# A change to a kernel

A Trainium2 kernel in raw Bass. Each change is traced through the code before it is run; then its result is given, and at the end why.

## The inputs

The reference program's inputs, by name, type and shape:

~~~text
x: float32 [2, 1024, 256]
ctx_1024: float32 [2, 154, 256]
g_xattn: float32 [4]
g_ffn: float32 [4]
L0_xattn_Wq: float32 [256, 256]
L0_xattn_Wk: float32 [256, 256]
L0_xattn_Wv: float32 [256, 256]
L0_xattn_gru_wih: float32 [768, 256]
L0_xattn_gru_whh: float32 [768, 256]
L0_xattn_gru_bih: float32 [768]
L0_xattn_gru_bhh: float32 [768]
L0_xattn_slot_norm_w: float32 [256]
L0_xattn_input_norm_w: float32 [256]
L0_ffn_packed_weight: int32 [16384]
L0_ffn_weight_scale: float32 [1]
L0_ffn_bias: float32 [256]
L1_xattn_wq: float32 [256, 256]
L1_xattn_bq: float32 [256]
L1_xattn_wk: float32 [256, 256]
L1_xattn_bk: float32 [256]
L1_xattn_wv: float32 [256, 256]
L1_xattn_bv: float32 [256]
L1_xattn_wo: float32 [256, 256]
L1_xattn_bo: float32 [256]
L1_ffn_weight: float32 [256, 256]
L1_ffn_aux_weight1: float32 [256, 256]
L1_ffn_aux_weight2: float32 [256, 256]
L1_ffn_bias: float32 [256]
L2_xattn_Wq: float32 [256, 256]
L2_xattn_bq: float32 [256]
L2_xattn_Wk: float32 [256, 256]
L2_xattn_bk: float32 [256]
L2_xattn_Wv: float32 [256, 256]
L2_xattn_bv: float32 [256]
L2_xattn_Wo: float32 [256, 256]
L2_xattn_bo: float32 [256]
L2_ffn_Wr: float32 [8, 256]
L2_ffn_br: float32 [8]
L2_ffn_W1: float32 [8, 1024, 256]
L2_ffn_b1: float32 [8, 1024]
L2_ffn_W2: float32 [8, 256, 1024]
L2_ffn_b2: float32 [8, 256]
L3_xattn_Wq: float32 [256, 256]
L3_xattn_bq: float32 [256]
L3_xattn_Wk: float32 [256, 256]
L3_xattn_bk: float32 [256]
L3_xattn_Wv: float32 [256, 256]
L3_xattn_bv: float32 [256]
L3_ffn_router_w: float32 [32, 256]
L3_ffn_router_bias: float32 [32]
L3_ffn_gate_w: float32 [32, 128, 256]
L3_ffn_up_w: float32 [32, 128, 256]
L3_ffn_down_w: float32 [32, 256, 128]
L3_ffn_sgate_w: float32 [512, 256]
L3_ffn_sup_w: float32 [512, 256]
L3_ffn_sdown_w: float32 [256, 512]
~~~

## The kernel

This version passes the check below. Parts that the changes do not touch are left out, as marked.

~~~python
from contextlib import ExitStack
import concourse.bass as bass
from concourse import mybir
F32 = mybir.dt.float32
BF16 = mybir.dt.bfloat16
I32 = mybir.dt.int32
U32 = mybir.dt.uint32
ALU = mybir.AluOpType
ACT = mybir.ActivationFunctionType
AX = mybir.AxisListType
P = 128
B, S, D, M = 2, 1024, 256, 154
C = D // P
T = B * S // P
GT = 4
GN = GT * P
G = T // GT
# ... lines 18 to 22 left out
E4, K4, F4 = 32, 4, 128
NT4 = K4 * T + E4
NQ = NT4 // 4
# ... lines 26 to 32 left out
class Chain:
    def __init__(self, eng, sem, per_turn=0, turn=0):
        self.eng, self.sem, self.n = eng, sem, 0
        self.base, self.per_turn = turn * per_turn, per_turn
# ... lines 37 to 43 left out
class Series:
    def __init__(self, sem, totals):
        self.sem, self.base, n = sem, {}, 0
        for stage, total in totals.items():
            self.base[stage] = n
            n += total
    def at(self, stage, n):
        return self.sem, self.base[stage] + n
def weight(ap):
    return ap.rearrange("(c p) n -> p c n", p=P)
def build(nc, d, out, last_stage):
    ctx = ExitStack()
    with ctx:
# ... lines 57 to 60 left out
        def series(name, totals):
            return Series(sem(name), totals)
        psum = ctx.enter_context(nc.psum_tensor("psum", [P, 8, 512], F32))
        bank = [psum[:, i] for i in range(8)]
        x_tok = sb("x_tok", [P, T, D])
# ... lines 66 to 69 left out
        arena = sb("arena", [P, 32768])
# ... lines 71 to 79 left out
        xnT = sb("xnT", [P, 2, C, GN])
# ... lines 81 to 146 left out
        side = sb("side", [P, 4608])
        wtri = side[:, 0:3 * C * D].rearrange("p (w c n) -> p w c n", w=3, c=C)
        wtri12 = side[:, 1536:2560].rearrange("p (w c n) -> p w c n", w=2, c=C)
        tri_out = side[:, 2560:4608].rearrange("p (u n) -> p u n", u=2)
# ... lines 151 to 161 left out
        gathered5 = side[:, 0:T * D].rearrange("p (k d) -> p k d", d=D)
# ... lines 163 to 176 left out
        GU = arena[:, 0:E4 * C * 2 * F4].rearrange("p (e c n) -> p e c n", e=E4, c=C)
        DOWN0 = E4 * C * 2 * F4
        DW = arena[:, DOWN0:DOWN0 + E4 * D].rearrange("p (e n) -> p e n", e=E4)
        TAIL = DOWN0 + E4 * D
        sgate = side[:, 0:C * FS].rearrange("p (c n) -> p c n", c=C)
        sup = side[:, C * FS:2 * C * FS].rearrange("p (c n) -> p c n", c=C)
        sdown = side[:, 2 * C * FS:2 * C * FS + FS // P * D].rearrange("p (h n) -> p h n", n=D)
# ... lines 184 to 190 stand in the diff
        qinT = xn_flat[:, 2048:4096].rearrange("p (u c n) -> p u c n", u=2, c=C)
        qout = xnT[:].rearrange("p u c n -> p (u c n)").rearrange("p (u n) -> p u n", u=2)
        qtanh = arena[:, 28672:29696].rearrange("p (u t n) -> p u t n", u=2, t=4)
        qhid = arena[:, 29696:30720].rearrange("p (u t n) -> p u t n", u=2, t=4)
        qhidT = arena[:, 30720:31744].rearrange("p (u n) -> p u n", u=2)
        gathered7 = arena[:, 0:T * K4 * D].rearrange("p (t k d) -> p t k d", t=T, k=K4)
        before = sb("before", [P, P], BF16)
# ... lines 198 to 202 left out
        route = {}
        for s_, E_, K_, NT_, region in ((5, E2, 1, NT2, xq[:].rearrange("p u n -> p (u n)").bitcast(F32)),
                                      (7, E4, K4, NT4, arena[:, TAIL:28672])):
# ... lines 206 to 210 left out
            route[s_] = dict(
# ... lines 212 to 217 left out
                any_hot=part(T * E_ // 2, BF16).rearrange("p (t e) -> p t e", t=T),
                earlier=part((T + 1) * E_ // 2, BF16).rearrange("p (t e) -> p t e", t=T + 1),
# ... lines 220 to 224 left out
                share=part(T * K_).rearrange("p (t k) -> p t k", k=K_) if K_ > 1 else None,
# ... lines 226 to 265 left out
        out_stored = sem("out_stored")
# ... lines 267 to 287 left out
        half_added = series("half_added", {s: G for s in (2, 4)})
# ... lines 289 to 298 left out
        logits_done, logits_read, hot_ready = (series(k, {s: G for s in (5, 7)}) for k in ("logits_done", "logits_read", "hot_ready"))
        earlier_ready = series("earlier_ready", {s: T for s in (5, 7)})
# ... lines 301 to 303 left out
        scattered = series("scattered", {5: 16 * T, 7: 16 * T * 4})
        in_loaded, stored = ([series(f"{k}{u}", {5: 8 * NT2, 7: 8 * NQ}) for u in range(2)] for k in ("in_loaded", "stored"))
        in_turned, inT_ready = (series(k, {5: NT2, 7: 2 * NQ}) for k in ("in_turned", "inT_ready"))
        hidden_done, out_done, out_ready = (series(k, {5: NT2, 7: NQ}) for k in ("hidden_done", "out_done", "out_ready"))
        hidden_turned = series("hidden_turned", {5: 2 * NT2, 7: NQ})
        hpre_copied, h_act = sem("hpre_copied"), sem("h_act")
        gathered5_in = [sem(f"gathered5_in{g}") for g in range(G)]
        (shares_shifted, shares_exp, shared_hid, shared_done, shared_added, shared_down, shared_tanh, qtanh_ready,
         qgate_ready, qhid_ready, qhidT_ready, w7_loaded) = (
            sem(k) for k in ("shares_shifted", "shares_exp", "shared_hid", "shared_done", "shared_added", "shared_down",
                             "shared_tanh", "qtanh_ready", "qgate_ready", "qhid_ready", "qhidT_ready", "w7_loaded"))
        ws_loaded = sem("ws_loaded")
# ... lines 316 to 321 left out
                             "rest_copied6", "pv_done6"))
        consts_made = sem("consts_made")
        gains_ready = sem("gains_ready")
        dve_step = sem("dve_step")
        xn_ready = series("xn_ready", {s: G for s in range(8)})
        turned = series("turned", {s: G * C for s in (0, 1, 3, 5, 6, 7)})
        xnT_ready = series("xnT_ready", {s: G * C for s in (0, 1, 3, 5, 6, 7)})
        h_ready = sem("h_ready")
        c_sq = sem("c_sq")
# ... lines 331 to 353 left out
        gate_done = {k: sem(f"gate_{k}_done") for k in ("hn", "r", "z", "xn")}
        gate_read = {k: sem(f"gate_{k}_read") for k in ("hn", "r", "z", "xn")}
        cand_ready = sem("cand_ready")
        slotsT_ready = sem("slotsT_ready")
        x_done = series("x_done", {s: G for s in range(8)})
        xs5 = nc.dram_tensor("xs5", (NT2 * P, D), F32, kind="Internal").ap()
        ys5 = nc.dram_tensor("ys5", (NT2 * P, D), F32, kind="Internal").ap()
        xs7 = nc.dram_tensor("xs7", (NT4 * P, D), F32, kind="Internal").ap()
        ys7 = nc.dram_tensor("ys7", (NT4 * P, D), F32, kind="Internal").ap()
        block = ctx.enter_context(nc.Block())
        def route_constants_gpsimd(pool):
# ... lines 365 to 374 left out
                               channel_multiplier=-1).then_inc(route_consts, 1)
# ... lines 376 to 382 stand in the diff
            pe.wait_ge(*wr_loaded)
# ... lines 384 to 395 left out
            pe.wait_ge(*earlier_ready.at(s, T))
            pe.wait_ge(*hot_ready.at(s, G))
            for n in range(T):
                dst = bank[4][:, n * E:(n + 1) * E]
                ins = pe.matmul(dst, before[:], r["any_hot"][:, n], start=True, stop=(n == 0))
                if n:
                    ins = pe.matmul(dst, ones_bf[:], r["earlier"][:, n], start=False, stop=True)
            ins.then_inc(ranks_done.sem, 1)
            pe.matmul(bank[5][0:E, 0:1], r["earlier"][:, T], ones_bf[:, 0:1], start=True, stop=True).then_inc(count_done.sem, 1)
# ... lines 405 to 411 left out
        def route_scalar(act, s):
            for g in range(G):
                if g >= 2 and s == 5:
                    act.wait_ge(*logits_done.at(s, g - 1))
                elif g >= 2:
                    act.wait_ge(*x_done.at(6, G))
                copy_turned(act, s, g, place(s, g))
        def route_vector(dve, ch, s, br):
# ... lines 420 to 422 left out
            for g in range(G):
# ... lines 424 to 441 left out
                ch.settle()
# ... lines 443 to 456 stand in the diff
            ch.step(dve.tensor_scalar(r["count_i"][0:E, 1:2], r["count_i"][0:E, 0:1], 7, None, ALU.arith_shift_right))
# ... lines 458 to 488 left out
        def scatter_gpsimd(pool, s, xs):
            r = route[s]
            pool.wait_ge(*slots_ready.at(s, 1))
            pool.wait_ge(zeroed, 2 * 16)
            for n in range(T):
                for k in range(r["K"]):
                    pool.indirect_dma_start(xs, bass.IndirectOffsetOnAxis(r["slot_i"][:, n, k:k + 1].bitcast(U32), 0),
                                            xn[:, n // GT, n % GT], None).then_inc(scattered.sem, 16)
        def shares_vector(dve, ch):
            r = route[7]
            top, share, total = r["top"][:, :, 0:K4], r["share"], r["total"]
            ch.step(dve.tensor_tensor(share, top, top[:, :, 0:1].broadcast_to([P, T, K4]), ALU.subtract))
            ch.settle()
            dve.tensor_copy(total[:, T:T + 1], gain(7)).then_inc(shares_shifted, 1)
            dve.wait_ge(shares_exp, 1)
            ch.step(dve.tensor_reduce(total[:, 0:T], share, AX.X, ALU.add))
            ch.settle()
            ch.step(dve.reciprocal(total[:, 0:T], total[:, 0:T]))
            ch.settle()
# ... lines 508 to 514 stand in the diff
                    pe.wait_ge(shared_hid, k - 1)
                for j, w in enumerate((sgate, sup)):
                    for c in range(C):
                        ins = pe.matmul(bank[2 * (k % 2) + j], w[:, c, h * P:(h + 1) * P], place(7, g)[:, c],
                                        start=(c == 0), stop=(c == C - 1))
                ins.then_inc(shared_done, 1)
            def down(g):
                pe.wait_ge(shared_hid, 4 * (g + 1))
                for t in range(GT):
                    if g and t % 2 == 0:
                        pe.wait_ge(shared_added, 2 * (g - 1) + t // 2 + 1)
                    for h in range(4):
                        ins = pe.matmul(bank[6 + t // 2][:, (t % 2) * D:(t % 2 + 1) * D], hshared[:, h, t * P:(t + 1) * P],
                                        sdown[:, h], start=(h == 0), stop=(h == 3))
                    if t % 2:
                        ins.then_inc(shared_down, 1)
# ... lines 531 to 555 stand in the diff
                if h == 0 and g:
                    dve.wait_ge(shared_down, 2 * g)
# ... lines 558 to 566 stand in the diff
                             ).then_inc(in_loaded[u].sem, 16)
            def store(q, u):
# ... lines 569 to 573 left out
            def step(q, u, first=False):
                sp.wait_ge(*in_turned.at(7, 2 * (q + 1)))
                load(q + 2, u)
                if not first:
                    sp.wait_ge(*out_ready.at(7, q))
# ... lines 579 to 581 left out
            with sp.Fori(1, NQ // 2 - 1) as j:
                step(2 * j, 0)
                step(2 * j + 1, 1)
            for q in range(NQ - 3, NQ):
                sp.wait_ge(*out_ready.at(7, q + 1))
                store(q, q % 2)
        def quads_tensor(pe):
# ... lines 589 to 612 left out
            def output(q, u, experts, first=False):
                if not first:
                    pe.wait_ge(*out_ready.at(7, q))
                pe.wait_ge(qhidT_ready, q + 1)
                for t, e in enumerate(experts):
                    ins = pe.matmul(bank[6 + t // 2][:, (t % 2) * D:(t % 2 + 1) * D], qhidT[:, u, t * P:(t + 1) * P],
                                    arena[:, bass.ds(e * D + DOWN0, D)], start=True, stop=True)
                ins.then_inc(out_done.sem, 1)
            def step(q, u, turn, first=False):
                now, ahead = experts_of(q), experts_of(q + 1)
                hidden(q + 1, 1 - u, ahead)
                turn_in(u, turn)
                output(q, u, now, first)
# ... lines 626 to 636 stand in the diff
                step(2 * j + 2, 0, j + 2)
            step(NQ - 3, 1, NQ // 2 - 1)
            hidden(NQ - 1, 1, experts_of(NQ - 1))
            output(NQ - 2, 0, experts_of(NQ - 2))
            turn_hidden(NQ - 1, 1)
            output(NQ - 1, 1, experts_of(NQ - 1))
# ... lines 643 to 665 left out
        def quads_vector(dve):
# ... lines 667 to 673 left out
            def copy_out(q, u):
                dve.wait_ge(*out_done.at(7, q + 1))
                dve.tensor_copy(qout[:, u], psum[:, 6:8].rearrange("p b n -> p (b n)")).then_inc(out_ready.sem, 1)
# ... lines 677 to 689 left out
            for u in range(2):
                dve.wait_ge(*stored[u].at(7, 16 * (NQ // 2 - 1)))
                copy_out(NQ - 2 + u, u)
        def gather7_gpsimd(pool):
            for u in range(2):
                pool.wait_ge(*stored[u].at(7, NQ // 2 * 16))
            for n in range(T):
                for k in range(K4):
                    pool.indirect_dma_start(gathered7[:, n, k], None, ys7,
                                            bass.IndirectOffsetOnAxis(route[7]["slot_i"][:, n, k:k + 1].bitcast(U32), 0)
                                            ).then_inc(gathered7_in[n // GT], 16)
        def combine7_vector(dve, ch):
            dve.wait_ge(shared_added, 2 * G)
            ch.settle()
            for g in range(G):
                dve.wait_ge(gathered7_in[g], 16 * GT * K4)
                for k in range(K4):
                    for n in range(g * GT, (g + 1) * GT):
                        ins = dve.scalar_tensor_tensor(x_tok[:, n], gathered7[:, n, k], route[7]["share"][:, n, k:k + 1],
                                                       x_tok[:, n], ALU.mult, ALU.add)
                        if k < K4 - 1:
                            ch.step(ins)
                    ch.settle()
                ins.then_inc(x_done.sem, 1)
        def expert_tiles_sync(sp):
            def load(i, u):
                sp.dma_start(xin[:, u], xs5[bass.ds(i * P, P), :]).then_inc(in_loaded[u].sem, 16)
            def store(i, u):
                sp.dma_start(ys5[bass.ds(i * P, P), :], yout[:, u]).then_inc(stored[u].sem, 16)
# ... lines 719 to 721 left out
            def step(q, u, first=False):
                sp.wait_ge(*in_turned.at(5, q + 1))
                load(q + 2, u)
                if not first:
                    sp.wait_ge(*out_ready.at(5, q))
# ... lines 727 to 732 left out
            for q in range(NT2 - 3, NT2):
                sp.wait_ge(*out_ready.at(5, q + 1))
# ... lines 735 to 811 left out
        def expert_tiles_vector(dve):
# ... lines 813 to 816 left out
            def copy_out(i, u):
                e = dve.value_load(ex[0:1, bass.ds(i, 1)], min_val=0, max_val=E2 - 1)
                dve.wait_ge(*out_done.at(5, i + 1))
                dve.tensor_tensor(yout[:, u], bank[6 + u][:, 0:D], b2row[:, bass.ds(e * D, D)], ALU.add).then_inc(out_ready.sem, 1)
# ... lines 821 to 841 left out
        def gather_gpsimd(pool):
            for u in range(2):
                pool.wait_ge(*stored[u].at(5, NT2 // 2 * 16))
            for n in range(T):
# ... lines 846 to 860 stand in the diff
            pe.wait_ge(*out_ready.at(5, NT2))
# ... lines 862 to 926 left out
        def single_tensor(pe):
            def scores(g):
                b = g // GB
                turn_group(pe, 6, g)
                pe.wait_ge(*xnT_ready.at(6, (g + 1) * C))
                if g == 0:
                    pe.wait_ge(ctx6_ready, 5)
                else:
                    pe.wait_ge(scores_read6, 2 * g)
                for t in range(GT):
                    for c in range(C):
                        ins = pe.matmul(bank[2 + t // 2][:, (t % 2) * M:(t % 2 + 1) * M], xnT[:, g % 2, c, t * P:(t + 1) * P],
                                        kq6[:, c, b * M:(b + 1) * M], start=(c == 0), stop=(c == C - 1))
                    if t % 2:
                        ins.then_inc(scored6, 1)
            pe.wait_ge(ctx6_ready, 2)
            scores(0)
            for g in range(G):
# ... lines 945 to 960 left out
                if g:
                    pe.wait_ge(*x_done.at(6, g))
# ... lines 963 to 968 left out
        def single_scalar(act):
# ... lines 970 to 974 left out
            for g in range(G):
# ... lines 976 to 979 left out
                for t in range(GT):
                    ins = act.activation(sc6[:, u, t], sc6[:, u, t], ACT.Exp, bias=col6[:, u, 1, t:t + 1], scale=D ** -0.5,
# ... lines 982 to 987 left out
        def single_vector(dve, ch):
            def scores(g):
                u, b = g % 2, g // GB
                if g >= 2:
                    dve.wait_ge(turned6, 2 * (g - 1))
                for half in range(2):
                    dve.wait_ge(scored6, 2 * g + half + 1)
                    dve.tensor_tensor(sc6[:, u, 2 * half:2 * half + 2],
                                      bank[2 + half][:, 0:2 * M].rearrange("p (t m) -> p t m", t=2),
                                      bias6[:, b * M:(b + 1) * M].unsqueeze(1).broadcast_to([P, 2, M]),
                                      ALU.add).then_inc(scores_read6, 1)
                dve.wait_ge(scores_read6, 2 * (g + 1))
# ... lines 1000 to 1018 stand in the diff
                    dve.wait_ge(pv_done6, 2 * g + t // 2 + 1)
# ... lines 1020 to 1027 stand in the diff
            for _ in range(NEWTON):
                ch.settle()
                ch.step(dve.tensor_tensor(t, y, y, ALU.mult))
                yield
                ch.settle()
                ch.step(dve.scalar_tensor_tensor(t, t, -0.5, v, ALU.mult, ALU.mult))
                yield
                ch.settle()
                ch.step(dve.scalar_tensor_tensor(y, t, 1.5, y, ALU.add, ALU.mult))
                yield
            ch.settle()
        def layer_norm_parts(dve, ch, s, g):
            u = g % 2
            for t in range(GT):
                ch.step(dve.bn_stats(stats[:, u, t], x_tok[:, g * GT + t]))
                yield
            ch.settle()
            for t in range(GT):
                ch.step(dve.bn_aggr(meanvar[:, u, t], stats[:, u, t]))
            yield
            ch.settle()
            v, y, t_ = (nwt[:, u, k, 0:GT] for k in range(3))
            ch.step(dve.tensor_scalar(v, meanvar[:, u, :, 1], LN_EPS, None, ALU.add))
            yield
            ch.settle()
            yield from rsqrt_newton(ch, v, y, t_)
            for t in range(GT):
                ins = dve.tensor_scalar(xn[:, g, t], x_tok[:, g * GT + t], meanvar[:, u, t, 0:1],
                                        nwt[:, u, 1, t:t + 1], ALU.subtract, ALU.mult)
# ... lines 1057 to 1065 stand in the diff
                if g >= 1:
# ... lines 1067 to 1074 left out
        def gain(s):
            k = (4 if s % 2 else 0) + s // 2
            return tanh_g[:, k:k + 1]
# ... lines 1078 to 1094 left out
        def mha_constants_gpsimd(pool):
            pool.wait_ge(*x_done.at(0, G))
# ... lines 1097 to 1106 left out
        def mha_gpsimd(pool, l, k):
            s = 2 + 2 * l
            for n in range(T):
# ... lines 1110 to 1112 left out
                for half in range(2):
                    hs = slice(8 * half, 8 * half + 8)
                    pool.wait_ge(*half_sums.at(s, 2 * n + half + 1))
# ... lines 1116 to 1124 left out
        def add_row_gpsimd(pool, s, k, g):
            pool.wait_ge(*xn_ready.at(s, g + 1))
            xs = x_tok[:, g * GT:(g + 1) * GT]
            pool.tensor_tensor(xs, xs, add_row[:, k].unsqueeze(1).broadcast_to([P, GT, D]), ALU.add).then_inc(row_added.sem, 1)
# ... lines 1129 to 1131 left out
        def context_slots_tensor(pe):
# ... lines 1133 to 1151 left out
            half = 3 * D // 2
# ... lines 1153 to 1252 left out
        def ternary_tensor(pe):
            pe.wait_ge(consts_made, 3)
            pe.wait_ge(tern_ready, 4)
            for g in range(G):
                u = g % 2
                pe.wait_ge(xq_ready, g + 1)
                if g == 0:
                    pe.wait_ge(*x_done.at(0, 1))
# ... lines 1261 to 1268 left out
                if g < 2:
                    pe.wait_ge(*x_done.at(0, G))
                else:
                    pe.wait_ge(*x_done.at(1, g - 1))
# ... lines 1273 to 1277 left out
        def mha_context_tensor(pe, l):
            s = 2 + 2 * l
            pe.wait_ge(wmha_loaded[l], 5 * 16)
            pe.wait_ge(*x_done.at(s - 1, G))
# ... lines 1282 to 1307 left out
        def mha_tensor(pe, l):
            s = 2 + 2 * l
            def turn(g):
                pe.wait_ge(*xn_ready.at(s, g + 1))
# ... lines 1312 to 1350 left out
            def values(n, c):
                g, t, b, u = n // GT, n % GT, n // (GT * GB), n % 2
                if t == 0 and g >= 1:
                    pe.wait_ge(*(x_done if c else half_added).at(s, g))
# ... lines 1355 to 1380 left out
        def tri_fold_tensor(pe):
            pe.wait_ge(w3_loaded, 3 * 16)
            pe.wait_ge(*x_done.at(2, G))
# ... lines 1384 to 1404 left out
        def context_slots_scalar(act):
# ... lines 1406 to 1411 left out
            half = 3 * D // 2
            for b in range(B):
                for k, (dst, n) in enumerate(((vW, P), (vWr, MR))):
                    act.wait_ge(c_vw, b * 2 + k + 1)
                    act.activation(dst[0:n, b, 0:half], bank[6][0:n, 0:half], ACT.Copy)
                    act.activation(dst[0:n, b, half:], bank[7][0:n, 0:half], ACT.Copy).then_inc(c_vw_copied, 1)
# ... lines 1418 to 1470 left out
        def empty_ring(eng, l, op, copy):
# ... lines 1472 to 1477 left out
            if op[0] == "turn":
                g, c = op[1:]
                copy(xnT[:, g % 2, c], src, None).then_inc(ring_read[r % 2].sem, 1)
# ... lines 1481 to 1488 left out
        def mha_scalar(act, l):
# ... lines 1490 to 1507 left out
            if l:
                act.wait_ge(*x_done.at(s - 1, G))
# ... lines 1510 to 1657 left out
        def quantise(dve, ch, g):
            top, scale, back = (amax[:, g, k] for k in range(3))
            dve.wait_ge(*xn_ready.at(1, g + 1))
# ... lines 1661 to 1669 left out
            ch.step(dve.tensor_scalar(back, back, gain(1), None, ALU.mult))
# ... lines 1671 to 1679 left out
        def finish_slots_vector(dve, ch):
            dve.wait_ge(gains_ready, 1)
            for g in range(G):
                for k in (2 * g, 2 * g + 1):
                    dve.wait_ge(slotsT_ready, k + 1)
                    xs = x_tok[:, 2 * k:2 * k + 2].rearrange("p t d -> p (t d)")
                    ins = dve.scalar_tensor_tensor(xs, bank[k], gain(0), xs, ALU.mult, ALU.add)
                    if k % 2:
                        ins.then_inc(x_done.sem, 1)
                    else:
                        ch.step(ins)
                next_norm(dve, ch, 0, g)
                if last_stage >= 1:
                    quantise(dve, ch, g)
        def next_norm(dve, ch, s, g):
            for _ in next_norm_parts(dve, ch, s, g):
                pass
        def next_norm_parts(dve, ch, s, g):
            if s < last_stage:
                dve.wait_ge(*x_done.at(s, g + 1))
                yield from layer_norm_parts(dve, ch, s + 1, g)
        def ternary_vector(dve, ch):
            for g in range(G):
                dve.wait_ge(*project_ready.at(1, g + 1))
                dve.wait_ge(*row_added.at(1, g + 1))
                for t in range(GT):
                    xs = x_tok[:, g * GT + t]
                    ins = dve.scalar_tensor_tensor(xs, bank[4 + 2 * (g % 2) + t // 2][:, (t % 2) * D:(t % 2 + 1) * D],
                                                   amax[:, g, 2, t:t + 1], xs, ALU.mult, ALU.add)
                    if t == GT - 1:
                        ins.then_inc(x_done.sem, 1)
                next_norm(dve, ch, 1, g)
        def mha_context_vector(dve, ch, l):
            s = 2 + 2 * l
            if l == 0:
                dve.wait_ge(masks_made, 1)
# ... lines 1716 to 1760 left out
            dve.tensor_scalar(row, row, gain(s), None, ALU.mult).then_inc(cvec_ready.sem, 1)
        def mha_vector(dve, ch, l):
# ... lines 1763 to 1776 left out
            def inverse_sums(n, half):
                dve.wait_ge(*pair_exp.at(s, 4 * n + 2 * half + 2))
                dve.reciprocal(rsum[:, n % 2, 8 * half:8 * half + 8], hsum[:, n % 2, 8 * half:8 * half + 8]).then_inc(half_sums.sem, 1)
            def finish(g):
                dve.wait_ge(*row_added.at(s, g + 1))
                for half in range(2):
                    dve.wait_ge(*half_projected.at(s, 2 * g + half + 1))
                    t0 = g * GT + 2 * half
                    xs = x_tok[:, t0:t0 + 2].rearrange("p t d -> p (t d)")
                    dve.scalar_tensor_tensor(xs, bank[half], gain(s), xs, ALU.mult,
                                             ALU.add).then_inc(x_done.sem if half else half_added.sem, 1)
            norm = iter(())
            for n, ops in head_steps():
                for op in ops:
                    next(norm, None)
                    next(norm, None)
# ... lines 1793 to 1807 left out
                for op in ops:
                    if op[0] == "project":
                        for _ in norm:
                            pass
                        finish(op[1])
                        norm = next_norm_parts(dve, ch, s, op[1])
            for _ in norm:
                pass
        def tri_vector(dve, ch):
            def finish(g):
                dve.wait_ge(tri_tanh, g + 1)
                xs = x_tok[:, g * GT:(g + 1) * GT].rearrange("p t d -> p (t d)")
                dve.scalar_tensor_tensor(xs, tri_out[:, g % 2], gain(3), xs, ALU.mult, ALU.add).then_inc(x_done.sem, 1)
                next_norm(dve, ch, 3, g)
            for g in range(G):
                u = g % 2
                dve.wait_ge(*project_ready.at(3, g + 1))
                dve.tensor_tensor(tri_out[:, u].rearrange("p (t d) -> p t d", d=D),
                                  psum[:, 4 + 2 * u:6 + 2 * u].rearrange("p b (t d) -> p (b t) d", d=D),
                                  add_row[:, 4].unsqueeze(1).broadcast_to([P, GT, D]), ALU.add).then_inc(tri_summed, 1)
                if g >= 1:
                    finish(g - 1)
            finish(G - 1)
        @block.sync
        def _(sp):
            sp.dma_start(x_tok[:], d["x"].rearrange("(t p) d -> p t d", p=P)).then_inc(x_loaded, 16)
# ... lines 1834 to 1852 left out
            if last_stage >= 2:
                sp.wait_ge(*x_done.at(0, G))
# ... lines 1855 to 1858 left out
            if last_stage >= 5:
                sp.wait_ge(*x_done.at(3, G))
# ... lines 1861 to 1864 left out
                sp.wait_ge(*x_done.at(4, G))
# ... lines 1866 to 1869 left out
            if last_stage >= 6:
                sp.wait_ge(*out_done.at(5, NT2))
                for k, name in enumerate(("wk6", "wv6", "wq6")):
# ... lines 1873 to 1893 stand in the diff
            pool.wait_ge(consts_made, 1)
            pool.affine_select(ident[:], ones[:], [[-1, P]], ALU.is_equal, 0.0, base=0,
                               channel_multiplier=1).then_inc(consts_made, 1)
            if last_stage >= 5:
# ... lines 1898 to 1906 left out
            pool.tensor_tensor(row, row, gain(1).broadcast_to([P, D]), ALU.mult).then_inc(rows_ready, 1)
            row = add_row[:, 3]
            pool.tensor_tensor(row, row, gain(6).broadcast_to([P, D]), ALU.mult).then_inc(rows_ready, 1)
            pool.wait_ge(c_ms, 1)
            slot_iterations_gpsimd(pool)
            if last_stage >= 2:
# ... lines 1913 to 1930 left out
        def _(pe):
# ... lines 1932 to 1936 left out
            if last_stage >= 1:
                ternary_tensor(pe)
            if last_stage >= 2:
                mha_context_tensor(pe, 0)
                mha_tensor(pe, 0)
            if last_stage >= 3:
                tri_fold_tensor(pe)
                tri_tensor(pe)
            if last_stage >= 4:
                mha_context_tensor(pe, 1)
                mha_tensor(pe, 1)
            if last_stage >= 5:
                route_tensor(pe, 5, wr5, (w5_loaded, 4 * 16), free=lambda: pe.wait_ge(*x_done.at(4, G)))
                expert_tiles_tensor(pe)
            if last_stage >= 6:
                single_context_tensor(pe)
# ... lines 1953 to 1960 stand in the diff
            act.activation(tanh_g[:], tanh_g[:], ACT.Tanh).then_inc(gains_ready, 1)
# ... lines 1962 to 1965 left out
            if last_stage >= 1:
                ternary_scalar(act)
            if last_stage >= 2:
                mha_scalar(act, 0)
            if last_stage >= 3:
                tri_scalar(act)
            if last_stage >= 4:
                mha_scalar(act, 1)
            if last_stage >= 5:
                route_scalar(act, 5)
                expert_tiles_scalar(act)
            if last_stage >= 6:
                single_context_scalar(act)
# ... lines 1979 to 1986 stand in the diff
            dve.wait_ge(x_loaded, 16)
# ... lines 1988 to 1994 left out
            if last_stage >= 2:
                mha_context_vector(dve, ch, 0)
                mha_vector(dve, ch, 0)
            if last_stage >= 3:
                tri_vector(dve, ch)
            if last_stage >= 4:
                mha_context_vector(dve, ch, 1)
                mha_vector(dve, ch, 1)
            if last_stage >= 5:
                route_vector(dve, ch, 5, br5)
# ... lines 2005 to 2019 stand in the diff
    import numpy as np
    import concourse.bacc as bacc
    from concourse.bass_utils import run_bass_kernel_spmd
# ... lines 2023 to 2067 left out
~~~

## The check

Each version is built for the chip and then run in the instruction-level simulator with its race detector on. The run must end, and the outputs must be finite and agree with the reference within bounds. A version can fail by a data race, a semaphore race, a deadlock, NaN or inf, wrong values, a read of memory that it has not written, or a refusal by the build. The simulator fills memory that was never written with NaN and refuses most reads of bytes that still belong to an earlier tile. The race detector takes semaphore waits and drains, with what follows from them, as order. Queue order serves between TensorE's matmuls and transposes, except in the row-tile case below; on another engine it does not order a compute instruction's write after an earlier compute instruction's read, whatever the distance. It also counts as data races, when nothing orders them, two engines on one PSUM bank and 32-partition quadrant, reads included; two matmuls from different row tiles of one tiling mode into one bank and quadrant; and two Pool instructions in which different Q7 cores both read or both write the same 16 partitions, the cores being counted from each operand's start partition. A wait on an engine's compute instruction covers its earlier compute instructions. Most reads of SBUF or PSUM bytes last written under another tensor's name are refused, padding included.

## Change 1, to the kernel above

~~~diff
--- before.py
+++ after.py
@@ -184,7 +184,8 @@
         wr7 = side[:, 3072:3072 + C * E4].rearrange("p (c n) -> p c n", c=C)
         br7 = side[:, 3136:3136 + E4]
         tanh_s = xq[:].rearrange("p u n -> p (u n)").bitcast(F32).rearrange("p (u n) -> p u n", u=2)
-        xnT_more = arena[:, 28672:28672 + 2048].rearrange("p (u c n) -> p u c n", u=2, c=C)
+        xnT_more = arena[:, 28672:28672 + 1024].rearrange("p (c n) -> p c n", c=C)
+        xnT_last = side[:, 3200:3200 + 1024].rearrange("p (c n) -> p c n", c=C)
         hshared = arena[:, 30720:30720 + 2048].rearrange("p (h n) -> p h n", n=GN)
         xn_flat = xn[:].rearrange("p g t d -> p (g t d)")
         qin = xn_flat[:, 0:2048].rearrange("p (u t d) -> p u t d", u=2, t=4)
@@ -376,7 +377,9 @@
             pool.affine_select(upto[:, 1], ones_bf[:, 0:32], [[1, 32]], ALU.is_ge, 0.0, base=0,
                                channel_multiplier=-1).then_inc(route_consts, 1)
         def place(s, g):
-            return xnT_more[:, g - 2] if s == 7 and g >= 2 else xnT[:, g % 2]
+            if s == 7 and g == 2:
+                return xnT_more
+            return xnT_last if s == 7 and g == 3 else xnT[:, g % 2]
         def route_tensor(pe, s, wr, wr_loaded, free):
             r = route[s]
             E = r["E"]
@@ -443,14 +446,14 @@
                 with nc.allow_low_precision(reason="sums of zeros and ones"):
                     dve.tensor_reduce(r["any_hot"][:, ts_], r["hot"][:, ts_].rearrange("p t k e -> p t e k"), AX.X,
                                       ALU.add).then_inc(hot_ready.sem, 1)
-            for n in range(T):
-                dve.wait_ge(*hot_ready.at(s, n // GT + 1))
-                if n:
-                    dve.wait_ge(*earlier_ready.at(s, n))
-                    ins = dve.tensor_tensor(r["earlier"][:, n + 1], r["earlier"][:, n], r["any_hot"][:, n], ALU.add)
-                else:
-                    ins = dve.tensor_copy(r["earlier"][:, 1], r["any_hot"][:, 0])
-                ins.then_inc(earlier_ready.sem, 1)
+                for n in range(g * GT, (g + 1) * GT):
+                    dve.wait_ge(*hot_ready.at(s, g + 1))
+                    if n:
+                        dve.wait_ge(*earlier_ready.at(s, n))
+                        ins = dve.tensor_tensor(r["earlier"][:, n + 1], r["earlier"][:, n], r["any_hot"][:, n], ALU.add)
+                    else:
+                        ins = dve.tensor_copy(r["earlier"][:, 1], r["any_hot"][:, 0])
+                    ins.then_inc(earlier_ready.sem, 1)
             dve.wait_ge(*count_done.at(s, 1))
             ch.step(dve.tensor_scalar(r["count_i"][0:E, 0:1], bank[5][0:E, 0:1], P - 1.0, None, ALU.add))
             ch.settle()
@@ -508,7 +511,7 @@
             ch.step(dve.tensor_scalar(total[:, 0:T], total[:, 0:T], gain(7), None, ALU.mult))
             ch.settle()
             ch.step(dve.tensor_tensor(share, share, total[:, 0:T].unsqueeze(2).broadcast_to([P, T, K4]), ALU.mult))
-        def shared_tensor(pe):
+        def shared_tensor(pe, groups):
             def hidden(k):
                 g, h = k // 4, k % 4
                 if k >= 2:
@@ -531,25 +534,26 @@
             pe.wait_ge(*slots_ready.at(7, 1))
             pe.wait_ge(*expert_ready.at(7, 1))
             pe.wait_ge(*logits_read.at(7, G))
-            for k in range(4 * G):
+            for k in range(4 * groups[0], 4 * groups[-1] + 4):
                 hidden(k)
-                if k and k % 4 == 0:
+                if k % 4 == 0 and k // 4 - 1 in groups:
                     down(k // 4 - 1)
-            down(G - 1)
-        def shared_scalar(act):
-            act.wait_ge(shares_shifted, 1)
-            act.activation(route[7]["share"], route[7]["share"], ACT.Exp).then_inc(shares_exp, 1)
-            for k in range(4 * G):
+            down(groups[-1])
+        def shared_scalar(act, groups):
+            if groups[0] == 0:
+                act.wait_ge(shares_shifted, 1)
+                act.activation(route[7]["share"], route[7]["share"], ACT.Exp).then_inc(shares_exp, 1)
+            for k in range(4 * groups[0], 4 * groups[-1] + 4):
                 act.wait_ge(shared_done, k + 1)
                 act.activation(tanh_s[:, k % 2], bank[2 * (k % 2)], ACT.Tanh, scale=0.5).then_inc(shared_tanh, 1)
-        def shared_vector(dve, ch):
+        def shared_vector(dve, ch, groups):
             def add(g):
                 for half in range(2):
                     dve.wait_ge(shared_down, 2 * g + half + 1)
                     t0 = g * GT + 2 * half
                     xs = x_tok[:, t0:t0 + 2].rearrange("p t d -> p (t d)")
                     dve.scalar_tensor_tensor(xs, bank[6 + half], gain(7), xs, ALU.mult, ALU.add).then_inc(shared_added, 1)
-            for k in range(4 * G):
+            for k in range(4 * groups[0], 4 * groups[-1] + 4):
                 g, h = k // 4, k % 4
                 dve.wait_ge(shared_tanh, k + 1)
                 ch.step(dve.scalar_tensor_tensor(tanh_s[:, k % 2], tanh_s[:, k % 2], 1.0, bank[2 * (k % 2)], ALU.add, ALU.mult))
@@ -558,9 +562,9 @@
                 ch.settle()
                 dve.scalar_tensor_tensor(hshared[:, h], tanh_s[:, k % 2], 0.5, bank[2 * (k % 2) + 1], ALU.mult,
                                          ALU.mult).then_inc(shared_hid, 1)
-                if h == 0 and g:
+                if h == 0 and g - 1 in groups:
                     add(g - 1)
-            add(G - 1)
+            add(groups[-1])
         def quads_sync(sp):
             def load(q, u):
                 sp.dma_start(qin[:, u], xs7[bass.ds(q * 4 * P, 4 * P), :].rearrange("(t p) d -> p t d", p=P)
@@ -626,11 +630,11 @@
                 turn_hidden(q + 1, 1 - u)
             pe.wait_ge(w7_loaded, 8 * 16)
             turn_in(0, 0)
-            pe.wait_ge(shared_hid, 4 * G)
+            pe.wait_ge(shared_hid, 4 * (G - 1))
             hidden(0, 0, experts_of(0))
             turn_in(1, 0)
             turn_hidden(0, 0)
-            pe.wait_ge(shared_added, 2 * G)
+            pe.wait_ge(shared_added, 2 * (G - 1))
             step(0, 0, 1, first=True)
             with pe.Fori(0, NQ // 2 - 2) as j:
                 step(2 * j + 1, 1, j + 1)
@@ -846,15 +850,14 @@
                 pool.indirect_dma_start(gathered5[:, n], None, ys5,
                                         bass.IndirectOffsetOnAxis(route[5]["slot_i"][:, n, 0:1].bitcast(U32), 0)
                                         ).then_inc(gathered5_in[n // GT], 16)
-        def combine_vector(dve, ch):
-            for n in range(T):
-                if n % GT == 0:
-                    dve.wait_ge(gathered5_in[n // GT], 16 * GT)
-                ins = dve.scalar_tensor_tensor(x_tok[:, n], gathered5[:, n], gain(5), x_tok[:, n], ALU.mult,
-                                         ALU.add)
+        def combine_parts(dve, ch, g):
+            dve.wait_ge(gathered5_in[g], 16 * GT)
+            for n in range(g * GT, (g + 1) * GT):
+                ins = dve.scalar_tensor_tensor(x_tok[:, n], gathered5[:, n], gain(5), x_tok[:, n], ALU.mult, ALU.add)
                 if n % GT == GT - 1:
                     ins.then_inc(x_done.sem, 1)
-                    next_norm(dve, ch, 5, n // GT)
+                yield
+            yield from next_norm_parts(dve, ch, 5, g)
         def single_context_tensor(pe):
             pe.wait_ge(max_found, 3)
             pe.wait_ge(*inT_ready.at(5, NT2))
@@ -1000,19 +1003,19 @@
                 ch.step(dve.tensor_reduce(col6[:, u, 0], sc6[:, u], AX.X, ALU.max))
                 ch.settle()
                 dve.tensor_scalar(col6[:, u, 1], col6[:, u, 0], -D ** -0.5, None, ALU.mult).then_inc(max_ready6, 1)
-            scores(0)
-            for g in range(G):
-                if g + 1 < G:
-                    scores(g + 1)
+            def finish(g):
                 u = g % 2
                 dve.wait_ge(exp_ready6, g + 1)
                 ch.step(dve.reciprocal(col6[:, u, 3], col6[:, u, 2]))
+                yield
                 ch.settle()
                 ch.step(dve.tensor_scalar(col6[:, u, 3], col6[:, u, 3], gain(6), None, ALU.mult))
+                yield
                 dve.wait_ge(turned6, 2 * g + 2)
                 if g >= 2:
                     dve.wait_ge(pv_done6, 2 * (g - 1))
                 dve.tensor_copy(probs6R[0:MR, u], bank[5][0:MR]).then_inc(rest_copied6, 1)
+                yield
                 dve.wait_ge(*row_added.at(6, g + 1))
                 ch.settle()
                 for t in range(GT):
@@ -1020,8 +1023,23 @@
                     xs = x_tok[:, g * GT + t]
                     ins = dve.scalar_tensor_tensor(xs, bank[6 + t // 2][:, (t % 2) * D:(t % 2 + 1) * D], col6[:, u, 3, t:t + 1],
                                                    xs, ALU.mult, ALU.add)
-                ins.then_inc(x_done.sem, 1)
-                next_norm(dve, ch, 6, g)
+                    if t == GT - 1:
+                        ins.then_inc(x_done.sem, 1)
+                    yield
+            combined = [combine_parts(dve, ch, g) for g in range(G)]
+            run(combined[0])
+            run(combined[1])
+            scores(0)
+            norm = iter(())
+            for g in range(G):
+                if g + 2 < G:
+                    run(combined[g + 2], norm)
+                if g + 1 < G:
+                    scores(g + 1)
+                run(finish(g), norm)
+                run(norm)
+                norm = next_norm_parts(dve, ch, 6, g)
+            run(norm)
         def rsqrt_newton(ch, v, y, t):
             dve = nc.vector
             ch.step(dve.tensor_scalar(y.bitcast(I32), v.bitcast(I32), -0.5, float(RSQRT_MAGIC), ALU.mult, ALU.add))
@@ -1057,9 +1075,13 @@
                 if t == GT - 1:
                     ins.then_inc(xn_ready.sem, 1)
                 yield
+        def run(parts, between=()):
+            between = iter(between)
+            for _ in parts:
+                next(between, None)
+                next(between, None)
         def layer_norm(dve, ch, s, g):
-            for _ in layer_norm_parts(dve, ch, s, g):
-                pass
+            run(layer_norm_parts(dve, ch, s, g))
         def turn_group(pe, s, g):
             pe.wait_ge(*xn_ready.at(s, g + 1))
             for c in range(C):
@@ -1873,21 +1895,23 @@
                     sp.dma_start(w6[:, k], weight(d[name])).then_inc(w6_loaded, 16)
                 sp.dma_start(vec6, d["vec6"].rearrange("p (v c) -> p v c", c=C)).then_inc(w6_loaded, 16)
             if last_stage >= 7:
-                for k in range(4):
-                    sp.dma_start(GU[:, 8 * k:8 * k + 8].rearrange("p e c n -> p (e c) n"),
-                                 d["gate_up"][8 * k * D:8 * (k + 1) * D].rearrange("(e p) n -> p e n", p=P)).then_inc(w7_loaded, 16)
-                    sp.dma_start(DW[:, 8 * k:8 * k + 8],
-                                 d["down"][8 * k * F4:8 * (k + 1) * F4].rearrange("(e p) n -> p e n", p=P)).then_inc(w7_loaded, 16)
                 sp.wait_ge(*x_done.at(5, G))
                 sp.dma_start(wr7, weight(d["wr7"])).then_inc(ws_loaded, 16)
                 sp.dma_start(br7, d["br7"].partition_broadcast(P)).then_inc(ws_loaded, 16)
                 sp.dma_start(sgate, weight(d["sgate"])).then_inc(ws_loaded, 16)
                 sp.dma_start(sup, weight(d["sup"])).then_inc(ws_loaded, 16)
                 sp.dma_start(sdown, weight(d["sdown"])).then_inc(ws_loaded, 16)
+                for k in range(4):
+                    sp.dma_start(GU[:, 8 * k:8 * k + 8].rearrange("p e c n -> p (e c) n"),
+                                 d["gate_up"][8 * k * D:8 * (k + 1) * D].rearrange("(e p) n -> p e n", p=P)).then_inc(w7_loaded, 16)
+                    sp.dma_start(DW[:, 8 * k:8 * k + 8],
+                                 d["down"][8 * k * F4:8 * (k + 1) * F4].rearrange("(e p) n -> p e n", p=P)).then_inc(w7_loaded, 16)
                 quads_sync(sp)
-            sp.wait_ge(*x_done.at(last_stage, G))
-            sp.dma_start(out.rearrange("(t p) d -> p t d", p=P), x_tok[:]).then_inc(out_stored, 16)
-            sp.wait_ge(out_stored, 16)
+            for g in range(G):
+                sp.wait_ge(*x_done.at(last_stage, g + 1))
+                sp.dma_start(out.rearrange("(t p) d -> p t d", p=P)[:, g * GT:(g + 1) * GT],
+                             x_tok[:, g * GT:(g + 1) * GT]).then_inc(out_stored, 16)
+            sp.wait_ge(out_stored, G * 16)
         @block.gpsimd
         def _(pool):
             pool.memset(ones[:], 1.0).then_inc(consts_made, 1)
@@ -1953,8 +1977,10 @@
                 single_tensor(pe)
             if last_stage >= 7:
                 route_tensor(pe, 7, wr7, (ws_loaded, 5 * 16), free=lambda: pe.wait_ge(*x_done.at(6, G)))
-                shared_tensor(pe)
+                shared_tensor(pe, range(G - 1))
                 quads_tensor(pe)
+                pe.wait_ge(*out_ready.at(7, NQ))
+                shared_tensor(pe, range(G - 1, G))
         @block.scalar
         def _(act):
             act.wait_ge(gains_loaded, 16)
@@ -1979,8 +2005,9 @@
                 single_scalar(act)
             if last_stage >= 7:
                 route_scalar(act, 7)
-                shared_scalar(act)
+                shared_scalar(act, range(G - 1))
                 quads_scalar(act)
+                shared_scalar(act, range(G - 1, G))
         @block.vector
         def _(dve):
             ch = Chain(dve, dve_step)
@@ -2005,15 +2032,13 @@
                 expert_tiles_vector(dve)
             if last_stage >= 6:
                 single_context_vector(dve, ch)
-            if last_stage >= 5:
-                combine_vector(dve, ch)
-            if last_stage >= 6:
                 single_vector(dve, ch)
             if last_stage >= 7:
                 route_vector(dve, ch, 7, br7)
                 shares_vector(dve, ch)
-                shared_vector(dve, ch)
+                shared_vector(dve, ch, range(G - 1))
                 quads_vector(dve)
+                shared_vector(dve, ch, range(G - 1, G))
                 combine7_vector(dve, ch)
 LAST = 7
 def kernel(**inputs):
~~~

### Trace

1. Hunks, in order.
   - `xnT_more` shrinks to arena 28672..29696; `xnT_last` is new at side 3200..4224.
   - `place` sends stage 7 groups 2 and 3 there.
   - `route_vector` moves the `earlier` sums into the group loop.
   - `shared_tensor`, `shared_scalar` and `shared_vector` take `groups` (banks 0-3, 6, 7; `tanh_s`, `hshared`).
   - `quads_tensor` waits for 4*(G-1)=12 and 2*(G-1)=6.
   - `combine_vector` becomes the generator `combine_parts`; `single_vector` interleaves it with norms; `run` is new.
   - SP: `w7_loaded` DMAs move after the `side` loads; the output is stored in four DMAs.
   - Engine blocks: group 3 of the shared expert runs after the quads.

2. Does `xnT_last` overlap live bytes? `hidden` has four h blocks of 128, so FS=512. `sgate` is 0..1024, `sup` 1024..2048, `sdown` 2048..3072, `wr7` 3072..3136 and `br7` 3136..3168. The new view spans 3200..4224, inside 4608, and C*GN=1024 fits the reshape. It does overlap `gathered5` (0..4096). The write is ScalarE's `copy_turned(act, s, g, place(s, g))`, preceded for g=3, s=7 by `act.wait_ge(*x_done.at(6, G))`. VectorE finishes every combine, at the latest in trip g=1, before the last `x_done` of stage 6. The old reads are therefore ordered.

3. Does `xnT_last` survive the quads? `qout` overwrites `xnT`, `qtanh` takes 28672..29696, `qhid` 29696..30720 and `qhidT` 30720..31744. None is in `side`. Groups 0 and 1 (`xnT`) and 2 (`xnT_more`) are consumed by TensorE before the quads. Group 3's operand and the three weights stay in `side`. `gathered7` is arena 0..16384.

4. Route sums. Trip g=0: `any_hot` 0..3 is produced with `hot_ready`, then `dve.wait_ge(*hot_ready.at(s, g + 1))` waits 1; n=0 copies to slot 1, and n=1 waits `earlier_ready` 1 and writes slot 2. Trip g=3 ends with slot 16 and `earlier_ready` at T=16, the value TensorE waits for. Slot 0 is not read by these lines. The counts equal the old ones.

5. First shared phase, groups 0..2: k=0..11. TensorE runs `down(0)` after hidden(4), `down(1)` after hidden(8), and `down(2)` at the end, waiting for `shared_hid` 12. VectorE adds group 0 at k=4, group 1 at k=8 and group 2 after k=11, leaving `shared_added` 6. At k=8 its `shared_down` wait is 4, which `down(1)` supplies after `shared_hid` 8. The quads' waits for 12 and 6 are met, and free banks 2-3 and 6-7 respectively; `turn_in(0, 0)` comes before the wait for 12, and its banks 0 and 1 are free by `down(2)`'s wait for `shared_hid` 12.

6. Second phase, k=12..15. TensorE first waits `out_ready.at(7, NQ)`, so the last copy from banks 6 and 7 is over. The last output follows every hidden and turn, whose PSUM readers feed it. hidden(12) needs `shared_hid` 11, and 12 is there; hidden(13) needs 12; hidden(14) needs 13, incremented at k=12. `down(3)` needs 16, then `shared_added` 5 and 6, already reached. `add(3)` needs `shared_down` 7 and 8. `g - 1 in groups` is false for g=3, so `add(2)` is not repeated. ScalarE skips the share exponential because `groups[0]` is 3.

7. Does `hshared[:, 0]` overwrite `qhidT` while TensorE reads it? VectorE writes it only after `shared_tanh` 13, which follows `shared_done` 13, an increment on a TensorE matmul after every `output`. A wait on it covers those reads. `combine7_vector` waits `shared_added` 8, so the group 3 additions precede its reads of `x_tok`.

8. Could the split deadlock? The VectorE order is shared 0..2, quads, shared 3, combine. Its last `copy_out` meets TensorE's new wait, and needs SP's stores and TensorE's last `out_done`, which comes before that wait. SP does not wait for shared group 3. Whether `quads_scalar` or the opening of `quads_vector` names `shared_hid` is in lines left out.

9. Stage 6 order on VectorE: combine 0, combine 1, scores(0). Trip 0: combine 2, scores(1), finish(0). Trip 1: combine 3 with norm(6,0) between, scores(2), finish(1). Trip 2: scores(3), finish(2) with norm(6,1). Trip 3: finish(3) with norm(6,2); then `run(norm)`. Scores(1) needs `xn_ready(6,2)`, already produced; scores(2) needs 3, produced in trip 0; scores(3) needs 4, from trip 1. finish(g) needs `row_added(6, g+1)`, which Pool gives after `xn_ready(6, g+1)`. The generators wait only for gathered rows or earlier VectorE increments. No cycle shows. An unseen wait for `x_done(5, G)` in `single_scalar` would matter, but the lines are left out.

10. Do interleaved norms share scratch? In trip 1, combine 3 uses u=1 and norm(6,0) uses u=0. finish(g) uses `col6` and `probs6R` instead. `run` keeps the unfinished `norm` iterator, as `iter` of a generator is that generator, and drains it with `run(norm)` before replacing it.

11. Norm(6,0) reuses `meanvar[:, 0]` after combine 2 read it as a pointer scalar in the `xn` writes. TensorE has not yet necessarily consumed `xn_ready(6,3)`, so is this a write after read without a wait? The Trainium skill warns that VectorE's drain does not make same-engine reads after writes safe, and the detector wants a wait for this reuse as well. Norm(6,0) issues `bn_stats` with `ch.step`, then `ch.settle()` before `bn_aggr`. That wait on a later VectorE instruction covers the earlier `xn` instructions. `nwt` is rewritten later still. `stats` itself was last read by a `bn_aggr` that was settled. Closed.

12. Chain with two generators: steps of one may enter between another's step and settle, which only raises the awaited count. Dependent reads still follow `ch.settle()` in their own generator. The bare combine instructions end in `x_done(5)`, waited by `next_norm_parts`. finish(g)'s `x_tok` writes end in `x_done(6)`, waited before norm(6,g). finish(g+2)'s rewrite of `col6[:, u, 3]` comes after that wait too.

13. `gathered5` now lives beyond scores(0). The printed writers of `side` after the gathers are the weight DMAs, behind `x_done(5, G)`, and `xnT_last`, behind `x_done(6, G)`. The `sc6` and `probs6R` addresses are left out. Weight loads already occupied 0..3168 during stage 6 in the passing version, so a stage 6 tenant could overlap `gathered5` only above 3168; nothing printed puts one there.

14. SP. GU/DW loads start later into the same arena bytes; the last view ends at 24576, and `w7_loaded` still totals 128. Output DMA g waits `x_done.at(7, g + 1)`, whose increment is on the last VectorE combine of that group; later groups touch other `x_tok` columns. Four DMAs give `out_stored` 64, and only the full 64 is awaited. `run` is defined before the engine block calls `single_vector`.

15. Forecast: pass. The riskiest new access is the late `hshared` write over `qhidT`, closed by `dve.wait_ge(shared_tanh, k + 1)` behind the TensorE `out_ready` wait. The remaining risk is in unseen waits and stage 6 addresses.

Verdict before the run: it passes the check (chance of passing: 80 in 100).

### Result

The version failed with a data race.

~~~text
RaceCondition: Single-core race (core 0)
WRITE(side) without proper synchronization with prior op READ(side) which is DVE instruction #1719, but this WRITE is only synchronized with DVE instructions through #1718. The current op is SDMA packets on HWDGE queue of SP (qSPDynamicHW) engines 0,1,2,3,4,5,6,7,8,9,10,11,12,13,14,15 (#103 on engine 0).
Prior Instruction I-10857 : DVE TensorScalarPtr wait:S[gathered5_in3]>=64 out=[dt.float32@x_tok_set+3072:[[4096, 128], [1, 256]]] in=[dt.float32@side_set+3072:[[4608, 128], [1, 256]], dt.float32@tanh_g_set+6:[[8, 128], [1, 1]], dt.float32@x_tok_set+3072:[[4096, 128], [1, 256]]] op0=AluOpType.mult reverse0=False op1=AluOpType.add reverse1=False apply_transpose=False is_tensor_scalar_addr=False is_scalar_tensor_tensor=True is_tensor_tensor_scan=False negate_second_output=False 
Current Instruction I-177 :  SP DMACopy wait:S[x_done]>=24 out=[dt.float32@side_set+3072:[[4608, 128], [32, 2], [1, 32]]] in=[dt.float32@in_wr7_set:[[32, 128], [4096, 2], [1, 32]]] queue=qSPDynamicHW mode=Copy oob_is_err=True cce_op=AluOpType.bypass single_packet=False ant_dge_precooked=True  update:S[ws_loaded]+=16
~~~

## Trying a fix

The message says that SP's write of `wr7`, behind `x_done` 24, is ordered only through DVE #1718; #1719 is the group 3 combine's read of `gathered5[:, 12]`. `x_done.at(5, G)` is 5*4+4=24, but the semaphore counts increments, whatever their stage. Combines 0 to 2 give 21, 22 and 23, and `finish(0)` gives 24 before `run(combined[g + 2], norm)` reaches combine 3 in trip 1. The same line makes norm(6,0) wait for 25 inside combine 3, whose own last instruction supplies it: a deadlock. Norm(6,0), advanced twice a part, could also raise `xn_ready` before norm(5,3). A repair must put combine 3 and its norm before the first `finish`. Placing it after `scores(1)` keeps combines and scores overlapped; raising SP's count alone would leave the deadlock.

~~~diff
--- before.py
+++ after.py
@@ -1033,8 +1033,10 @@
             norm = iter(())
             for g in range(G):
-                if g + 2 < G:
-                    run(combined[g + 2], norm)
+                if g == 0:
+                    run(combined[2])
                 if g + 1 < G:
                     scores(g + 1)
+                if g == 0:
+                    run(combined[3])
                 run(finish(g), norm)
                 run(norm)
~~~

Combine 3 now gives `x_done` 24 and norm(5,3) the fourth stage 6 `xn_ready`, both before `finish(0)`. SP's wait then covers every read of `gathered5`, and norm(6,0) waits for 25, already issued by `finish(0)`. Norms of stage 6 still interleave with later finishes. No total changes. What remains is whatever the early stop hid: left-out stage 7 waits, tenants of `side` above 3200 and the late group 3 of the shared expert. Chance of passing: 80 in 100.

The patched version passed the check.

The run confirms that with combine 3 before `finish(0)` the race is gone and the interleaved order ends; the patched version was not run on a chip. The patch cures the fault. It gives up running combine 3 after `finish(0)` and beside norm(6,0), which keeps only `finish(1)`. The first try's "A repair must put combine 3 and its norm before the first `finish`" is too strong: separate counters for the two stages, in both `x_done` and `xn_ready`, would also part their thresholds. Even with the shared counters and these thresholds, only combine 3's `x_done` increment has to precede that of `finish(0)`; norm(5,3) need only raise `xn_ready` before norm(6,0) does.

## Why change 1 failed

A wait on a cumulative semaphore names a count, not a stage: `Series.at` returns a base plus n, and any stage's increment can meet it. A threshold stands for a stage's end only while no later stage's increment can help to meet it. Before the change, `combine_vector` ran to its end, norms included, before `single_vector` began, so the counts of `x_done` and `xn_ready` followed the stages.

The stall is the rule's other side: an engine must not wait for a count that cannot be reached without an increment standing later in its own queue. No run showed it, since the race stopped the check first.

The rule on waits comes from the message and the code. A chip is harmed: the Trainium skill's architecture page calls unsynchronised concurrent access a real hazard, and its hang page names unsatisfiable waits.

The trace in hindsight. Step 9 set out the deciding order, combine 2, finish(0), then combine 3, yet put no numbers on `x_done`. It claimed the generators "wait only for gathered rows or earlier VectorE increments". That claim is false for norm(6,0), and so is "No cycle shows". A running count beside that order would have shown both the early release and the wait that cannot be met. Step 15 then placed the remaining risk in unseen waits and addresses, while the fault stood in the printed order.

Step 13 took "behind `x_done(5, G)`" as a name for stage 5's end, when `at` returns only a threshold. Step 12 made the same assumption twice: in the failing version norm(5,3)'s wait for 24 is already met by finish(0), and norm(6,0)'s wait for 25 is not met where it stands. Step 2's close survives, since 28 needs all eight increments of stages 5 and 6.

Step 9 also let `xn_ready` pass. Norm(6,0), advanced two parts per combine part, would issue its stage 7 increment before norm(5,3)'s stage 6 one, so 28 could be met wrongly (not run; the stall comes first). The patched version lacks this fault too, because norm(5,3) ends before norm(6,0) starts.

To carry over. When a change interleaves two stages that increment one cumulative semaphore, write out the increments in the new issue order and check every stage's threshold against that running count.
